# A change to a kernel

A Trainium2 kernel in raw Bass. Each change is traced through the code before it is run; then its result is given, and at the end why.

## The inputs

From the reference program:

~~~python
kernel_name = 'mk_gnn_preln_d4_gnn_r32_dc3f7c'
~~~

The reference program's inputs, by name, type and shape:

~~~text
x: float32 [50000, 96]
src: int32 [50000]
dst: int32 [50000]
edge_attr_32: float32 [50000, 32]
edge_attr_96: float32 [50000, 96]
edge_weight: float32 [50000]
L0_gnn_Wq: float32 [96, 96]
L0_gnn_bq: float32 [96]
L0_gnn_Wk: float32 [96, 96]
L0_gnn_bk: float32 [96]
L0_gnn_We: float32 [96, 96]
L0_gnn_be: float32 [96]
L0_gnn_Wv: float32 [96, 96]
L0_gnn_bv: float32 [96]
L1_gnn_mW1: float32 [128, 96]
L1_gnn_mb1: float32 [96]
L1_gnn_mW2: float32 [96, 96]
L1_gnn_mb2: float32 [96]
L1_gnn_gW1: float32 [128, 96]
L1_gnn_gb1: float32 [96]
L1_gnn_gW2: float32 [96, 1]
L1_gnn_gb2: float32 [1]
L1_gnn_uW1: float32 [192, 96]
L1_gnn_ub1: float32 [96]
L1_gnn_uW2: float32 [96, 96]
L1_gnn_ub2: float32 [96]
L1_gnn_ln_g: float32 [96]
L1_gnn_ln_b: float32 [96]
L3_gnn_W: float32 [96, 96]
L3_gnn_b: float32 [96]
~~~

## The kernel

This version passes the check below. Parts that the changes do not touch are left out, as marked.

~~~python
from contextlib import ExitStack
import concourse.bass as bass
from concourse import mybir
P = 128
N = 50000
D = 96
HEADS = 8
HD = D // HEADS
ED = 32
CH = -(-N // (P * 8)) * 8
J = 8
NB = CH // J
PAIRS = NB // 2
PER = [PAIRS + 1, PAIRS]
K = 4
HALF = J // 2
OF = [len(range(h, NB, K)) for h in range(K)]
GB = K
ROWS = P * CH
# ... lines 20 to 22 left out
CHS = CH + J
SLOTS = P * CHS
# ... lines 25 to 32 left out
WP = 2
KW = 2 * D + WP
TURN = 8 * P
# ... lines 36 to 41 left out
I32 = mybir.dt.int32
# ... lines 43 to 48 left out
    def __init__(self, eng, sem, per_step=0):
        self.eng, self.sem, self.per_step = eng, sem, per_step
        self.first, self.base, self.n = 0, 0, 0
    def loop(self):
        self.first, self.n = self.n, 0
    def step(self, index):
        self.base, self.n = index * self.per_step + self.first, 0
    def add(self, ins):
        ins.then_inc(self.sem, 1)
        self.n += 1
    def settle(self):
        self.eng.wait_ge(self.sem, self.base + self.n)
    def do(self, ins):
        self.add(ins)
        self.settle()
    def end(self):
        assert self.n == self.per_step, (self.n, self.per_step)
class Stream:
    def __init__(self, pair):
        self.pair, self.base = pair, [0] * K
    def __getitem__(self, h):
        return self.pair[h]
    def wait(self, eng, h, count):
        eng.wait_ge(self.pair[h], count + self.base[h])
# ... lines 73 to 75 left out
def after(eng, sem, count):
    if isinstance(count, int) and count < 1:
        return
    eng.wait_ge(sem, count)
# ... lines 80 to 87 left out
    last = (total - 1 + min(min(lags), 0)) // K
# ... lines 89 to 114 left out
def program(nc, x, src, dst, edge_attr_32, edge_attr_96, edge_weight,
            Wq, bq, Wk, bk, We, be, Wv, bv,
            mW1, mb1, mW2, mb2, gW1, gb1, gW2, gb2, uW1, ub1, uW2, ub2, ln_g, ln_b, W3, b3, out):
    V, A, T, G = nc.vector, nc.scalar, nc.tensor, nc.gpsimd
# ... lines 119 to 121 left out
    kv_t = dram("kv_t", ROWS, KW)
    hd_t = dram("hd_t", ROWS, D)
    e_t = dram("e_t", ROWS, D)
    xd_t = dram("xd_t", ROWS, D)
    hT_t = dram("hT_t", D, NB * TURN)
    h1_t = dram("h1_t", ROWS + SLOTS, D)
# ... lines 128 to 137 left out
    x_tail = dram("x_tail", CH, D)
# ... lines 139 to 141 left out
    with outer:
        def sb(name, shape, dt=F32, ctx=outer):
            return ctx.enter_context(nc.sbuf_tensor(name, shape, dt))
        def ps(name, shape, ctx):
            return ctx.enter_context(nc.psum_tensor(name, shape, F32))
        s_stream = [Stream([nc.alloc_semaphore(name=f"gathered{k}_{h}") for h in range(K)]) for k in range(3)]
        s_single = nc.alloc_semaphore(name="gathered_single")
        of_pass, stale = [], []
        def sem(name):
            of_pass.append(nc.alloc_semaphore(name=name))
            return of_pass[-1]
        def hand_over():
            for s in stale:
                nc.release_semaphore(s)
            stale[:] = of_pass
            of_pass.clear()
        def clear_stale(sp):
            for s in stale:
                sp.sem_clear(s)
        def sems(name):
            return [sem(f"{name}_{h}") for h in range(2)]
        def quad(name):
            return [sem(f"{name}_{h}") for h in range(K)]
        def cols(t, b):
            return t[:, bass.ds(b * J, J)]
        def rows_of(table, first, b):
            return table[first:first + ROWS, :].rearrange("(p j) d -> p j d", p=P)[:, bass.ds(b * J, J), :]
        def slots_of(table, first, b):
            return table[first:first + SLOTS, :].rearrange("(p j) d -> p j d", p=P)[:, bass.ds(b * J, J), :]
        def turned_of(table, b):
            return table[:, bass.ds(b * TURN, TURN)]
        def begun(count, run):
            return lambda b, n, h: None if isinstance(b, int) and b < count else run(b, n, h)
        def edges_only(run):
            return lambda b, n, h: None if isinstance(b, int) and b == NB else run(b, n, h)
        def load_padded(eng, tile, whole, tail, b, done):
            v = whole[0:FULL * CH, :].rearrange("(p j) d -> p j d", j=CH)
            c = bass.ds(b * J, J)
            eng.dma_start(tile[0:SPLIT], v[0:SPLIT, c, :]).then_inc(done, 16)
            eng.dma_start(tile[SPLIT:FULL], v[SPLIT:FULL, c, :]).then_inc(done, 16)
            eng.dma_start(tile[FULL:P], tail.rearrange("(a j) d -> a j d", a=1)[:, c, :]).then_inc(done, 16)
        def load_column(eng, tile, vec, first, done):
            v = vec[first:first + FULL * CH].rearrange("(p j) -> p j", j=CH)
            rest = vec[first + FULL * CH:N].rearrange("(a j) -> a j", a=1)
            eng.dma_start(tile[0:SPLIT], v[0:SPLIT]).then_inc(done, 16)
            eng.dma_start(tile[SPLIT:FULL], v[SPLIT:FULL]).then_inc(done, 16)
            eng.dma_start(tile[FULL:P, 0:N - first - FULL * CH], rest).then_inc(done, 16)
        ident = sb("ident", [P, P])
        B = sb("B", [P, P])
# ... lines 191 to 206 left out
        s_turn_v, s_turn_p, s_turn_s = (nc.alloc_semaphore(name=f"{e}_turns") for e in ("vector", "pool", "sync"))
        s_w = sem("weights_loaded")
        weight_loads = []
# ... lines 210 to 219 left out
        r_rows = weight("r_rows", [(0, 1, 0, D, row(ln_g)), (0, 1, D, 2 * D, row(ln_b)),
                                   (0, 1, 2 * D, 3 * D, row(b3))], 3 * D, 1, outer)
        r_all = sb("r_all", [P, 3, D])
        nodes = outer.enter_context(ExitStack())
        dst_i = sb("dst_i", [P, CH], I32, nodes)
        w_kvq = weight("w_kvq", [(0, D, 0, D, Wk), (0, D, D, 2 * D, Wv), (0, D, 2 * D, 3 * D, Wq),
# ... lines 226 to 230 left out
        w_m2 = weight("w_m2", [(0, D, 0, D, mW2), (D, D + 1, 0, D, row(mb2))], D)
        w_g2 = weight("w_g2", [(0, D, 0, 1, gW2), (D, D + 1, 0, 1, row(gb2))], 1)
        w_ua = weight("w_ua", [(0, D, 0, D, uW1[0:D, :]), (D, D + 1, 0, D, row(ub1))], D)
        w_ub = weight("w_ub", [(0, D, 0, D, uW1[D:2 * D, :])], D, D)
# ... lines 235 to 238 left out
        w_mu = sb("w_mu", [D + 1, D], F32, nodes)
# ... lines 240 to 247 left out
        def ln_stats(dve, own, b, xin, st, mv, s_mv, w=J):
# ... lines 249 to 256 left out
            last.then_inc(s_mv, 1)
        def ln_root(act, b, mv, rn, s_mv, s_sd):
            after(act, s_mv, b + 1)
            A.activation(rn[:, 2, :], mv[:, :, 1], ACT.Sqrt, bias=eps[:]).then_inc(s_sd, 1)
        def ln_scale(dve, own, b, mv, rn, s_sd, s_rn):
            after(dve, s_sd, b + 1)
            own.do(V.reciprocal(rn[:, 0, :], rn[:, 2, :]))
            V.scalar_tensor_tensor(out=rn[:, 1, :], in0=mv[:, :, 0], scalar=-1.0, in1=rn[:, 0, :],
                                   op0=ALU.mult, op1=ALU.mult).then_inc(s_rn, 1)
# ... lines 266 to 275 left out
        def ln_norm(act, b, xin, to, rn, s_rn, func, w=J):
# ... lines 277 to 280 left out
        def gather_rows(act, n, h, index, b, s_ix, s_free):
            s_free.wait(act, h, 16 * J * n)
            A.copy(idx_s[:, h, :], cols(index, b)).then_inc(s_ix, 1)
        def gathers(table, to, h, done):
            G.sem_inc(s_turn_p)
# ... lines 286 to 293 left out
        def scan_step(dve, own, h, w, g, S, slots=2, s_s=None, done=None):
            for j in range(J):
                before = S[:, (h - 1) % slots, J - 1, 0:w] if j == 0 else S[:, h % slots, j - 1, 0:w]
                own.add(V.scalar_tensor_tensor(out=S[:, h % slots, j, 0:w], in0=before, scalar=scan_s[:, h, j, 0:1],
                                               in1=g[:, j, 0:w], op0=ALU.mult, op1=ALU.add))
                last = V.scalar_tensor_tensor(out=F[:, 0:w], in0=g[:, j, 0:w], scalar=scan_s[:, h, j, 1:2],
                                              in1=F[:, 0:w], op0=ALU.mult, op1=ALU.add)
                if j < J - 1 or s_s is None:
                    own.add(last)
                else:
                    last.then_inc(s_s, 1)
# ... lines 305 to 350 stand in the diff
                    for to, a in weight_loads:
                        sp.dma_start(to, a).then_inc(s_w, 16)
                    sp.wait_ge(s_zero, 1)
                    for tail, whole, w in ((x_tail, x, D), (e96_tail, edge_attr_96, D), (e32_tail, edge_attr_32, ED)):
                        sp.dma_start(tail[0:TAIL, :], whole[FULL * CH:N, :]).then_inc(s_tail, 16)
                        sp.dma_start(tail[TAIL:TAIL + 96, :], zeros[0:96, 0:w]).then_inc(s_tail, 16)
# ... lines 357 to 362 stand in the diff
                    pool.wait_ge(s_iota, 1)
                    G.affine_select(out=ident[:], in_=ident[:], compare_op=ALU.not_equal, fill=1.0, base=0,
                                    pattern=[[-1, P]], channel_multiplier=1).then_inc(s_iota, 1)
                    G.memset(tri[:], 1.0).then_inc(s_iota, 1)
                    pool.wait_ge(s_iota, 3)
                    G.affine_select(out=tri[:], in_=tri[:], compare_op=ALU.is_gt, fill=0.0, base=0,
                                    pattern=[[1, P]], channel_multiplier=-1).then_inc(s_iota, 1)
# ... lines 370 to 388 stand in the diff
                    V.memset(dst_i[:], NONE).then_inc(s_pad, 1)
                    V.memset(nxt_i[:], NONE).then_inc(s_pad, 1)
                    V.memset(src_i[:], 0).then_inc(s_pad, 1)
                    V.memset(wts[:], 0.0).then_inc(s_pad, 1)
                    V.memset(zeros[:], 0.0).then_inc(s_zero, 1)
                    own.add(V.memset(ones[:], 1.0))
                    own.add(V.memset(eps[:], EPS))
                    own.add(V.memset(dg[:], 1.0))
# ... lines 397 to 405 stand in the diff
                    own.do(V.tensor_copy(last_f[:], last_i[:]))
                    own.settle()
                    V.tensor_scalar(diag[:], ident[:], dst_f[:, 0:1], None, ALU.mult).then_inc(s_diag, 1)
                    own.add(V.tensor_tensor(m[:, 1:CH], dst_f[:, 1:CH], dst_f[:, 0:CH - 1], ALU.is_equal))
                    own.do(V.tensor_scalar(fm[:], dst_f[:], dst_f[:, 0:1], None, ALU.is_equal))
                    own.add(V.tensor_tensor_scan(cnt[:], m[:], ones[:], 0.0, ALU.mult, ALU.add))
                    own.do(V.tensor_tensor_scan(wsum[:], m[:], wts[:], 0.0, ALU.mult, ALU.add))
# ... lines 413 to 422 stand in the diff
                                                   op0=ALU.mult, op1=ALU.add))
                    own.add(V.reduce_sum(seen[:, 0:1], fm[:], AX))
                    own.do(V.tensor_tensor(tmp[:], fm[:], wts[:], ALU.mult))
                    own.add(V.reduce_sum(seen[:, 1:2], tmp[:], AX))
                    own.add(V.tensor_scalar(dg[:, 0:CH], cnt[:], 1.0, None, ALU.add))
                    own.do(V.tensor_scalar(wd[:, 0:CH], wsum[:], 1.0, None, ALU.add))
                    own.add(V.scalar_tensor_tensor(out=at_f[:], in0=seen[:, 0:1], scalar=-1.0, in1=row_f[:, 0:1],
                                                   op0=ALU.add, op1=ALU.add))
                    own.add(V.scalar_tensor_tensor(out=dg[:, CH:CH + 1], in0=seen[:, 0:1], scalar=1.0,
                                                   in1=carry[:, 0:1], op0=ALU.add, op1=ALU.add))
                    own.do(V.scalar_tensor_tensor(out=wd[:, CH:CH + 1], in0=seen[:, 1:2], scalar=1.0,
                                                  in1=carry[:, 1:2], op0=ALU.add, op1=ALU.add))
                    own.add(V.tensor_copy(idx_f[:], at_f[:]))
                    V.tensor_scalar(root[:], wd[:], 1e-30, None, ALU.max).then_inc(s_r, 1)
# ... lines 437 to 453 left out
                    own.add(V.tensor_copy(scan[:, :, 0], m[:]))
                    own.add(V.tensor_copy(scan[:, :, 1], fm[:]))
                    own.do(V.tensor_copy(scan[:, :, 2], wts[:]))
                    own.do(V.tensor_scalar(tmp[:], nxt_f[:], -1.0, 1.0, ALU.mult, ALU.add))
                    own.do(V.tensor_tensor(nxt_f[:], tmp[:], fm[:], ALU.mult))
                    own.do(V.reduce_sum(cz[:], nxt_f[:], AX))
                    own.do(V.tensor_scalar(cz[:], cz[:], -FAR, FAR, ALU.mult, ALU.add))
                    own.do(V.tensor_tensor(tmp[:], tmp[:], nxt_f[:], ALU.subtract))
                    own.do(V.tensor_scalar(tmp[:], tmp[:], -FAR, FAR, ALU.mult, ALU.add))
                    own.add(V.memset(out_e[:, CH:CHS], NONE))
                    own.do(V.tensor_tensor(tmp[:], tmp[:], dst_f[:], ALU.add))
# ... lines 465 to 586 stand in the diff
                    def stats(b, n, h):
                        dve.wait_ge(s_x[h], 48 * (n + 1))
                        s_g.wait(dve, h, 16 * J * (n + 1))
                        after(dve, s_rn, b - 3)
                        own1.step(b)
                        for s in range(2):
                            for j in range(J):
                                last = V.bn_stats(st[:, h, s * J + j, :], xs[:, h, s, j, :])
                        own1.do(last)
                        own1.end()
                        dve.sem_inc(s_turn_v)
                        for j in range(2 * J):
                            last = V.bn_aggr(mv[:, h, j, :], st[:, h, j, :])
                        last.then_inc(s_mv, 1)
                    def scale(b, n, h):
# ... lines 602 to 604 left out
                    def copy(b, n, h):
                        dve.wait_ge(s_st[h], 32 * n)
                        for i in range(4):
                            after(dve, s_kf, 4 * b + i + 1)
                            V.tensor_copy(kv[:, h, 2 * i:2 * i + 2, WP:KW], kb[i][:]).then_inc(s_kd, 1)
# ... lines 610 to 612 left out
        with ExitStack() as p0:
# ... lines 614 to 616 left out
            hT = sb("d1_hT", [D, K, 2, 4 * P], F32, p0)
            uT = sb("d1_uT", [D + 1, 2, 2, 4 * P], F32, p0)
            h0 = sb("d1_h0", [P, K, J, D], F32, p0)
            xs = sb("d1_x", [P, K, J, D], F32, p0)
# ... lines 621 to 624 left out
            st = sb("d1_st", [P, 2, J, 6], F32, p0)
            mv = sb("d1_mv", [P, K, 2, J, 2], F32, p0)
            rn = sb("d1_rn", [P, K, 4, 2, J], F32, p0)
# ... lines 628 to 632 left out
            s_ea, s_ht, s_h0, s_x, s_se, s_st, s_sc = (
                quad("d1_ea_in"), quad("d1_turned_in"), quad("d1_h0_in"), quad("d1_x_in"),
                quad("d1_e_stored"), quad("d1_stored"), s_stream[0])
            s_te, s_tc, s_eo, s_ee, s_pu, s_ut, s_po, s_hs = map(sems, (
                "d1_te_full", "d1_te_copied", "d1_eo_full", "d1_e_ready", "d1_pu_full", "d1_gelu",
                "d1_po_full", "d1_h_ready"))
            s_sl, s_one, s_mv, s_rn, s_ln, s_x2, s_mv2, s_y0 = map(sem, (
                "d1_slots", "d1_ones", "d1_stats", "d1_scale", "d1_ln_ready", "d1_x2_ready", "d1_stats2",
                "d1_y0_ready"))
            s_own1, s_own2, s_own3, s_own4 = map(sem, (
                "d1_vector_stats", "d1_vector_scale", "d1_vector_x2", "d1_vector_stats2"))
            with nc.Block() as block:
                @block.sync
                def _(sp):
                    def load(b, n, h):
                        after(sp, s_te[0], b - 3)
                        after(sp, s_te[1], b - 3)
                        load_padded(sp, ea[:, h], edge_attr_96, e96_tail, b, s_ea[h])
                    def load_turned(b, n, h):
                        after(sp, s_pu[0], b - 3)
                        after(sp, s_pu[1], b - 3)
                        sp.sem_inc(s_turn_s)
                        sp.dma_start(hT[:, h].rearrange("d g e -> d (g e)"), turned_of(hT_t, b)
                                     ).then_inc(s_ht[h], 16)
                    def load_h0(b, n, h):
                        after(sp, s_hs[0], b - 3)
                        after(sp, s_hs[1], b - 3)
                        sp.sem_inc(s_turn_s)
                        sp.dma_start(h0[:, h], rows_of(h1_t, 0, b)).then_inc(s_h0[h], 16)
# ... lines 662 to 664 left out
                    def store_e(b, n, h):
                        after(sp, s_ee[0], b + 1)
                        after(sp, s_ee[1], b + 1)
                        sp.sem_inc(s_turn_s)
                        sp.dma_start(rows_of(e_t, 0, b), ee[:, h]).then_inc(s_se[h], 16)
                    def store(b, n, h):
                        after(sp, s_y0, b + 1)
                        sp.sem_inc(s_turn_s)
                        sp.dma_start(rows_of(x2n_t, 0, b), x2[:, h]).then_inc(s_st[h], 16)
                        sp.dma_start(rows_of(y_t, Y_STATIC, b), y0[:, h]).then_inc(s_st[h], 16)
                    skewed(sp, (6, store_e), (2, load_x), (-2, load), (7, store), (0, load_h0), (-2, load_turned))
                    clear_stale(sp)
                    for h in range(K):
                        sp.wait_ge(s_se[h], 16 * OF[h])
                        sp.wait_ge(s_st[h], 32 * OF[h])
                @block.gpsimd
                def _(pool):
# ... lines 682 to 692 left out
                    for h in range(K):
                        s_sc.wait(pool, h, 16 * J * OF[h])
                @block.tensor
                def _(pe):
                    pe.wait_ge(s_one, 2)
                    def turn(g):
# ... lines 699 to 733 left out
                def _(act):
                    def slots(b, n, h):
                        s_sc.wait(act, h, 16 * J * n)
                        A.copy(idx_s[:, h, :], cols(seg_i, b)).then_inc(s_sl, 1)
                        A.copy(seg_s[:, h], cols(seg, b)).then_inc(s_sl, 1)
                    def turned(g):
                        def run(b, n, h):
                            after(act, s_eo[g], b - 1)
                            after(act, s_te[g], b + 1)
                            A.copy(eaT[0:D, h % 2, g, :], te[g][0:D, :]).then_inc(s_tc[g], 1)
# ... lines 744 to 751 left out
                    def evict(g):
                        def run(b, n, h):
                            act.wait_ge(s_se[h], 16 * n)
                            after(act, s_eo[g], b + 1)
                            A.copy(ee[:, h, 4 * g:4 * g + 4, :], eo[g][:]).then_inc(s_ee[g], 1)
                        return run
                    def norm(b, n, h):
                        after(act, s_x2, b - 3)
                        after(act, s_rn, b + 1)
                        for j in range(J):
                            last = A.activation(ln[:, h, j, :], hs[:, h, j, :], ACT.Identity,
                                                scale=rn[:, h, 0, 0, j:j + 1], bias=rn[:, h, 1, 0, j:j + 1])
                        last.then_inc(s_ln, 1)
                    def norm2(b, n, h):
                        act.wait_ge(s_st[h], 32 * n)
                        after(act, s_rn, b + 2)
                        k = (h + 1) % K
                        for j in range(J):
                            last = A.activation(y0[:, h, j, :], x2[:, h, j, :], ACT.Relu,
                                                scale=rn[:, k, 0, 1, j:j + 1], bias=rn[:, k, 1, 1, j:j + 1])
# ... lines 772 to 775 left out
                def _(dve):
# ... lines 777 to 780 left out
                    V.memset(eaT[D:D + 1], 1.0).then_inc(s_one, 1)
# ... lines 782 to 796 left out
                    def scale(b, n, h):
# ... lines 798 to 824 left out
        with ExitStack() as p1:
            gk = sb("e0_kv", [P, K, J, KW], F32, p1)
            ee = sb("e0_e", [P, K, J, D], F32, p1)
            xs = sb("e0_x", [P, K, J, D], F32, p1)
# ... lines 829 to 837 left out
            hh = sb("e0_h", [P, K, J, D], F32, p1)
            hT = sb("e0_hT", [D + 1, 2, 2, 4 * P], F32, p1)
# ... lines 840 to 843 left out
            st = sb("e0_st", [P, J, 6], F32, p1)
            mv = sb("e0_mv", [P, K, J, 2], F32, p1)
            rn = sb("e0_rn", [P, K, 3, J], F32, p1)
            td = [ps(f"e0_td{g}", [P, 4 * P], p1) for g in range(2)]
            qb = [ps(f"e0_qb{g}", [P, 4 * D], p1) for g in range(2)]
            tp = [ps(f"e0_tp{g}", [P, 4 * P], p1) for g in range(2)]
            ub = [ps(f"e0_ub{g}", [P, 4, D], p1) for g in range(2)]
            pc = qb[0][:, 0:WZ]
            s_hd, s_e, s_x, s_g, s_ss, s_sh = (
                quad("e0_hd_in"), quad("e0_e_in"), quad("e0_x_in"), s_stream[0], quad("e0_sums_stored"),
                quad("e0_h_stored"))
            s_td, s_dc, s_qf, s_qk, s_tp, s_tc, s_uf, s_uc, s_sb, s_su = map(sems, (
                "e0_td_full", "e0_td_copied", "e0_q_full", "e0_q_by_k", "e0_tp_full", "e0_tp_copied", "e0_u_full",
                "e0_u_ready", "e0_xb_stored", "e0_u_stored"))
            s_ix, s_ms, s_pe, s_ke, s_rs, s_sc, s_ex, s_rd, s_s, s_rz, s_ho, s_x1, s_xb, s_mv, s_sd, s_rn, s_h = map(sem, (
# ... lines 859 to 861 left out
            s_own1, s_own2, s_own3, s_own4, s_v, s_cr, s_x0, s_one = map(sem, (
# ... lines 863 to 866 left out
            with nc.Block() as block:
                @block.sync
                def _(sp):
# ... lines 870 to 892 left out
                    def store_h(b, n, h):
                        after(sp, s_h, b + 1)
                        sp.sem_inc(s_turn_s)
                        sp.dma_start(slots_of(h1_t, ROWS, b), hh[:, h]).then_inc(s_sh[h], 16)
# ... lines 897 to 912 left out
                    def step(b, n, h):
                        after(pool, s_ix, b + 1)
                        after(pool, s_rd, b - 3)
                        after(pool, s_pe, b - 3)
                        gathers(kv_t, lambda j: gk[:, h, j, :], h, s_g[h])
# ... lines 918 to 970 left out
                    def slots(b, n, h):
                        gather_rows(act, n, h, src_i, b, s_ix, s_g)
# ... lines 973 to 991 left out
                    def norm(b, n, h):
                        after(act, s_tp[0], b - 3)
                        after(act, s_tp[1], b - 3)
                        act.wait_ge(s_sh[h], 16 * n)
                        ln_norm(act, b, x1[:, h], hh[:, h], rn[:, h], s_rn, ACT.Relu, tiles(b, J)).then_inc(s_h, 1)
# ... lines 997 to 1077 left out
                    def add(b, n, h):
                        dve.wait_ge(s_x[h], 16 * (n + 1))
                        after(dve, s_h, b - 3)
                        after(dve, s_xb, b - 3)
                        V.tensor_tensor(x1[:, h], ho[:], xs[:, h], ALU.add).then_inc(s_x1, 1)
# ... lines 1083 to 1167 left out
                    def load(b, n, h):
                        after(sp, s_tp, 2 * b - 6)
                        load_padded(sp, xe[:, h, :, 0:ED], edge_attr_32, e32_tail, b, s_e[h])
# ... lines 1171 to 1200 left out
                    def step(b, n, h):
                        after(pool, s_ix, b + 1)
                        after(pool, s_tp, 2 * b - 6)
                        gathers(h1_t, lambda j: xe[:, h, j, ED:ED + D], h, s_g[h])
# ... lines 1205 to 1280 left out
                    def slots(b, n, h):
                        gather_rows(act, n, h, row_e, b, s_ix, s_g)
# ... lines 1283 to 1322 left out
                    def norm(b, n, h):
                        after(act, s_x2, b - 3)
                        ln_norm(act, b, hs[:, h], ln[:, h], rn[:, h], s_rn, ACT.Identity, tiles(b, J)).then_inc(s_ln, 1)
# ... lines 1326 to 1500 left out
                    def load(b, n, h):
                        after(sp, s_x3, b - 3)
                        sp.sem_inc(s_turn_s)
                        sp.dma_start(xn[:, h], rows_of(x2n_t, 0, b)).then_inc(s_xn[h], 16)
                        sp.dma_start(yn[:, h], rows_of(y_t, Y_STATIC, b)).then_inc(s_xn[h], 16)
# ... lines 1506 to 1544 left out
                def _(pool):
                    def step(b, n, h):
                        after(pool, s_ix, b + 1)
                        after(pool, s_ss, b - 3)
                        gathers(y_t[0:Y_ROWS[1], :], lambda j: g_[:, h, j, :], h, s_g[h])
                    skewed(pool, (0, step))
# ... lines 1551 to 1561 left out
                    def add(b, n, h):
                        after(pe, s_ss, b + 1)
                        for g in range(2):
                            last = T.matmul(pu[h % 2][g][:], ident[:], S[:, h % 2, 4 * g:4 * g + 4, :], start=False, stop=True)
                        last.then_inc(s_up, 1)
# ... lines 1567 to 1586 left out
                    def slots(b, n, h):
                        gather_rows(act, n, h, row_y[1], b, s_ix, s_g)
                        after(act, s_ss, b - 3)
                        A.copy(scan_s[:, h], cols(scan, b)).then_inc(s_ms, 1)
# ... lines 1591 to 1604 left out
                    def norm(b, n, h):
                        after(act, s_tp, 2 * b - 2)
                        ln_norm(act, b, x3[:, h], h3[:, h % 2], rn[:, h], s_rn, ACT.Relu).then_inc(s_h, 1)
                    def turned(b, n, h):
                        after(act, s_pz, 2 * b - 2)
                        for g in range(2):
                            after(act, s_tp, 2 * b + 1 + g)
                            A.copy(hT[:, h % 2, g, :], tp[g][0:D, :]).then_inc(s_tc, 1)
# ... lines 1613 to 1795 left out
                        def slots(b, n, h):
                            s_g.wait(act, h, gathered(r, n, h))
                            A.copy(idx_s[:, h, :], cols(row_y[odd], b)).then_inc(s_ix, 1)
                            after(act, s_ss, r * NB + b - 3)
                            A.copy(scan_s[:, h], cols(scan, b)).then_inc(s_ix, 1)
# ... lines 1801 to 1876 left out
                    def load(b, n, h):
                        after(sp, s_up, b - 3)
                        sp.dma_start(yo[:, h], slots_of(y_t, Y_SLOTS[0], b)).then_inc(s_ld[h], 16)
                        sp.dma_start(cs[:, h], slots_of(c_t, 0, b)).then_inc(s_ld[h], 16)
# ... lines 1881 to 1896 left out
                    def step(b, n, h):
                        after(pool, s_ix, b + 1)
                        after(pool, s_ss, b - 3)
                        gathers(y_t[0:Y_ROWS[0], :], lambda j: g_[:, h, j, :], h, s_g[h])
# ... lines 1901 to 1937 left out
                    def slots(b, n, h):
                        s_g.wait(act, h, 16 * J * n)
                        A.copy(idx_s[:, h, :], cols(row_y[0], b)).then_inc(s_ix, 1)
                        after(act, s_ss, b - 3)
                        A.copy(scan_s[:, h], cols(scan, b)).then_inc(s_ms, 1)
# ... lines 1943 to 1949 left out
                    def norm(b, n, h):
                        after(act, s_tp, 2 * b - 2)
                        ln_norm(act, b, x3[:, h], h3[:, h % 2], rn[:, h], s_rn, ACT.Relu, tiles(b, J)).then_inc(s_h, 1)
# ... lines 1953 to 2035 left out
                    def step(b, n, h):
                        after(pool, s_ix, b + 1)
                        after(pool, s_gw, b - 3)
                        gathers(z_t, lambda j: g_[:, h, j, :], h, s_g[h])
# ... lines 2040 to 2079 left out
                    def slots(b, n, h):
                        s_g.wait(act, h, 16 * J * n)
                        A.copy(idx_s[:, h, :], cols(row_e, b)).then_inc(s_ix, 1)
                        after(act, s_ss, b - 3)
                        A.copy(scan_s[:, h], cols(scan, b)).then_inc(s_ms, 1)
# ... lines 2085 to 2154 left out
~~~

## The check

Each version is built for the chip and then run in the instruction-level simulator with its race detector on. The run must end, and the outputs must be finite and agree with the reference within bounds. A version can fail by a data race, a semaphore race, a deadlock, NaN or inf, wrong values, a read of memory that it has not written, or a refusal by the build. The simulator fills memory that was never written with NaN and refuses most reads of bytes that still belong to an earlier tile.

## Change 1, to the kernel above

~~~diff
--- before.py
+++ after.py
@@ -305,46 +305,63 @@
                 own.settle()
             if s_s is not None:
                 dve.wait_ge(s_s, done)
-        with ExitStack() as ph:
-            nxt_i = sb("nxt_i", [P, CH], I32, ph)
-            dst_f = sb("dst_f", [P, CH], F32, ph)
-            nxt_f = sb("nxt_f", [P, CH], F32, ph)
-            wts = sb("wts", [P, CH], F32, ph)
-            m = sb("m", [P, CH], F32, ph)
-            fm = sb("fm", [P, CH], F32, ph)
-            ones = sb("ones", [P, CH], F32, ph)
-            cnt = sb("cnt", [P, CH], F32, ph)
-            wsum = sb("wsum", [P, CH], F32, ph)
-            row_i = sb("row_i", [P, CH], I32, ph)
-            row_f = sb("row_f", [P, CH], F32, ph)
-            slot_i = sb("slot_i", [P, CH], I32, ph)
-            slot_f = sb("slot_f", [P, CH], F32, ph)
-            last_i = sb("last_i", [P, 1], I32, ph)
-            last_f = sb("last_f", [P, 1], F32, ph)
-            tmp = sb("tmp", [P, CH], F32, ph)
-            diag = sb("diag", [P, P], F32, ph)
-            tri = sb("tri", [P, P], F32, ph)
-            ends = sb("ends", [P, 2], F32, ph)
-            carry = sb("carry", [P, 2], F32, ph)
-            cz = sb("cz", [P, 1], F32, ph)
-            dg = sb("dg", [P, CHS], F32, ph)
-            wd = sb("wd", [P, CHS], F32, ph)
-            root = sb("root", [P, CHS], F32, ph)
-            t2 = sb("t2", [P, CHS], F32, ph)
-            seen = sb("seen", [P, 2], F32, ph)
-            at_f = sb("at_f", [P, 1], F32, ph)
-            p_first = ps("p_first", [P, P], ph)
-            p_carry = ps("p_carry", [P, 2], ph)
+        with ExitStack() as p0:
+            nxt_i = sb("nxt_i", [P, CH], I32, p0)
+            dst_f = sb("dst_f", [P, CH], F32, p0)
+            nxt_f = sb("nxt_f", [P, CH], F32, p0)
+            wts = sb("wts", [P, CH], F32, p0)
+            m = sb("m", [P, CH], F32, p0)
+            fm = sb("fm", [P, CH], F32, p0)
+            ones = sb("ones", [P, CH], F32, p0)
+            cnt = sb("cnt", [P, CH], F32, p0)
+            wsum = sb("wsum", [P, CH], F32, p0)
+            row_i = sb("row_i", [P, CH], I32, p0)
+            row_f = sb("row_f", [P, CH], F32, p0)
+            slot_i = sb("slot_i", [P, CH], I32, p0)
+            slot_f = sb("slot_f", [P, CH], F32, p0)
+            last_i = sb("last_i", [P, 1], I32, p0)
+            last_f = sb("last_f", [P, 1], F32, p0)
+            tmp = sb("tmp", [P, CH], F32, p0)
+            diag = sb("diag", [P, P], F32, p0)
+            tri = sb("tri", [P, P], F32, p0)
+            ends = sb("ends", [P, 2], F32, p0)
+            carry = sb("carry", [P, 2], F32, p0)
+            cz = sb("cz", [P, 1], F32, p0)
+            dg = sb("dg", [P, CHS], F32, p0)
+            wd = sb("wd", [P, CHS], F32, p0)
+            root = sb("root", [P, CHS], F32, p0)
+            t2 = sb("t2", [P, CHS], F32, p0)
+            seen = sb("seen", [P, 2], F32, p0)
+            at_f = sb("at_f", [P, 1], F32, p0)
             s_pad, s_in, s_tail = sem("padding_set"), sem("edges_loaded"), sem("tails_written")
             s_iota, s_zero, s_v, s_diag, s_pf = (sem("iotas"), sem("zeros_set"), sem("graph_vector"),
                                                  sem("diag_ready"), sem("first_broadcast"))
             s_b, s_pc, s_bc = sem("b_and_ends"), sem("carry_summed"), sem("rows_broadcast")
             s_r, s_q = sem("degrees_ready"), sem("degree_roots")
+            s_dl, s_dst = sem("targets_loaded"), sem("target_rows_ready")
+            xs = sb("n0_x", [P, K, 2, J, D], F32, p0)
+            hh = sb("n0_h", [P, K, 2, J, D], F32, p0)
+            hT = sb("n0_hT", [D + 1, K, 2, 4 * P], F32, p0)
+            kv = sb("n0_kv", [P, K, J, KW], F32, p0)
+            st = sb("n0_st", [P, K, 2 * J, 6], F32, p0)
+            mv = sb("n0_mv", [P, K, 2 * J, 2], F32, p0)
+            rn = sb("n0_rn", [P, K, 3, 2 * J], F32, p0)
+            w_m2T = sb("n0_w_m2T", [D, D + 1], F32, p0)
+            tp = [[ps(f"n0_tp{k}{g}", [P, 4 * P], p0) for g in range(2)] for k in range(2)]
+            kb = [ps(f"n0_kb{k}", [P, 2, 2 * D], p0) for k in range(4)]
+            s_x, s_g, s_st, s_sh, s_sx = (quad("n0_x_in"), s_stream[0], quad("n0_stored"), quad("n0_h_stored"),
+                                          quad("n0_own_stored"))
+            s_ix, s_mv, s_sd, s_rn, s_h, s_tp, s_tc, s_kf, s_kd, s_one = map(sem, (
+                "n0_rows_set", "n0_stats", "n0_root", "n0_scale", "n0_h_ready", "n0_tp_full", "n0_tp_copied",
+                "n0_kv_full", "n0_kv_copied", "n0_ones"))
+            s_own1, s_own2, s_kz, s_wf, s_wc = map(sem, (
+                "n0_vector_stats", "n0_vector_scale", "n0_pointers_zeroed", "n0_weights_full", "n0_weights_copied"))
+            p_first, p_carry = kb[0][:, 0, 0:P], kb[1][:, 0, 0:2]
             with nc.Block() as block:
                 @block.sync
                 def _(sp):
                     sp.wait_ge(s_pad, 4)
-                    load_column(sp, dst_i, dst, 0, s_in)
+                    load_column(sp, dst_i, dst, 0, s_dl)
                     load_column(sp, nxt_i, dst, 1, s_in)
                     load_column(sp, src_i, src, 0, s_in)
                     load_column(sp, wts, edge_weight, 0, s_in)
@@ -357,6 +374,33 @@
                         sp.dma_start(tail[TAIL + 96:CH, :], zeros[0:CH - TAIL - 96, 0:w]).then_inc(s_tail, 16)
                     sp.wait_ge(s_tail, 16 * 9)
                     sp.wait_ge(s_w, 16 * len(weight_loads))
+                    def load(b, n, h):
+                        after(sp, s_h, b - 3)
+                        load_padded(sp, xs[:, h, 0], x, x_tail, b, s_x[h])
+                    def store_own(b, n, h):
+                        s_g.wait(sp, h, 16 * J * (n + 1))
+                        sp.sem_inc(s_turn_s)
+                        sp.dma_start(rows_of(xd_t, 0, b), xs[:, h, 1]).then_inc(s_sx[h], 16)
+                    def store_h(b, n, h):
+                        after(sp, s_h, b + 1)
+                        sp.sem_inc(s_turn_s)
+                        sp.dma_start(rows_of(h1_t, 0, b), hh[:, h, 0]).then_inc(s_sh[h], 16)
+                        sp.dma_start(rows_of(hd_t, 0, b), hh[:, h, 1]).then_inc(s_sh[h], 16)
+                    def store_turned(b, n, h):
+                        after(sp, s_tc, 2 * b + 2)
+                        sp.sem_inc(s_turn_s)
+                        sp.dma_start(turned_of(hT_t, b), hT[0:D, h].rearrange("d g e -> d (g e)")
+                                     ).then_inc(s_st[h], 16)
+                    def store_kv(b, n, h):
+                        after(sp, s_kd, 4 * b + 4)
+                        sp.sem_inc(s_turn_s)
+                        sp.dma_start(rows_of(kv_t, 0, b), kv[:, h]).then_inc(s_st[h], 16)
+                    skewed(sp, (1, store_own), (3, store_turned), (2, store_h), (4, store_kv), (-2, load))
+                    clear_stale(sp)
+                    for h in range(K):
+                        sp.wait_ge(s_sx[h], 16 * OF[h])
+                        sp.wait_ge(s_sh[h], 32 * OF[h])
+                        sp.wait_ge(s_st[h], 32 * OF[h])
                 @block.gpsimd
                 def _(pool):
                     G.memset(ident[:], 0.0).then_inc(s_iota, 1)
@@ -370,19 +414,81 @@
                     G.iota(row_i[:], [[1, CH]], base=0, channel_multiplier=CH).then_inc(s_iota, 1)
                     G.iota(slot_i[:], [[1, CH]], base=ROWS, channel_multiplier=CHS).then_inc(s_iota, 1)
                     G.iota(last_i[:], [[1, 1]], base=ROWS + CH, channel_multiplier=CHS).then_inc(s_iota, 1)
-                    pool.wait_ge(s_w, 16 * len(weight_loads))
-                    G.partition_broadcast(r_all[:].rearrange("p a d -> p (a d)"), r_rows[:]).then_inc(s_bc, 1)
+                    pool.wait_ge(s_iota, 7)
+                    def step(b, n, h):
+                        after(pool, s_ix, b + 1)
+                        after(pool, s_h, b - 3)
+                        pool.wait_ge(s_sx[h], 16 * n)
+                        gathers(x, lambda j: xs[:, h, 1, j, :], h, s_g[h])
+                        if isinstance(b, int) and b == K - 1:
+                            pool.wait_ge(s_one, 1)
+                            pool.wait_ge(s_w, 16 * len(weight_loads))
+                            G.partition_broadcast(r_all[:].rearrange("p a d -> p (a d)"), r_rows[:]).then_inc(s_bc, 1)
+                        if isinstance(b, int) and b == 0:
+                            G.memset(hT[D:D + 1], 1.0).then_inc(s_one, 1)
+                    skewed(pool, (0, step))
                 @block.tensor
                 def _(pe):
                     pe.wait_ge(s_diag, 1)
-                    T.matmul(p_first[:], ones[:, 0:P], diag[:], start=True, stop=True).then_inc(s_pf, 1)
+                    T.matmul(p_first, ones[:, 0:P], diag[:], start=True, stop=True).then_inc(s_pf, 1)
                     pe.wait_ge(s_b, 1)
-                    T.matmul(p_carry[:], B[:], ends[:], start=True, stop=True).then_inc(s_pc, 1)
+                    T.matmul(p_carry, B[:], ends[:], start=True, stop=True).then_inc(s_pc, 1)
+                    pe.wait_ge(s_w, 16 * len(weight_loads))
+                    pe.wait_ge(s_iota, 7)
+                    T.transpose(kb[3][0:D, 0, 0:D + 1], w_m2[:], ident[0:D + 1, 0:D + 1]).then_inc(s_wf, 1)
+                    pe.wait_ge(s_wc, 1)
+                    T.matmul(kb[3][0:D + 1, 1, 0:D], w_m2T[:], w_ub[:], start=True, stop=True).then_inc(s_wf, 1)
+                    pe.wait_ge(s_wc, 2)
+                    def turn(b, n, h):
+                        after(pe, s_h, b + 1)
+                        for g in range(2):
+                            after(pe, s_tc, 2 * b + g - 3)
+                            for j in range(4):
+                                last = T.transpose(tp[h % 2][g][0:D, j * P:(j + 1) * P], hh[:, h, 0, 4 * g + j, :],
+                                                   ident[:])
+                            last.then_inc(s_tp, 1)
+                    def product(b, n, h):
+                        for i in range(4):
+                            after(pe, s_tc, 2 * b + i // 2 + 1)
+                            after(pe, s_kd, 4 * b + i - 3)
+                            for j in range(2 * i, 2 * i + 2):
+                                last = T.matmul(kb[i][:, j % 2, :], hT[:, h, j // 4, j % 4 * P:(j % 4 + 1) * P],
+                                                w_kvq[:, 0:2 * D], start=True, stop=True)
+                            last.then_inc(s_kf, 1)
+                    pe.wait_ge(s_one, 1)
+                    skewed(pe, (4, product), (3, turn))
                 @block.scalar
                 def _(act):
+                    def slots(b, n, h):
+                        gather_rows(act, n, h, dst_i, b, s_ix, s_g)
+                    act.wait_ge(s_dst, 1)
+                    for b in range(K):
+                        slots(b, 0, b)
                     act.wait_ge(s_r, 1)
                     A.activation(kc_e[:, :, 2], dg[:], ACT.Sqrt).then_inc(s_q, 1)
                     A.activation(root[:], root[:], ACT.Sqrt).then_inc(s_q, 1)
+                    act.wait_ge(s_wf, 1)
+                    A.copy(w_m2T[:], kb[3][0:D, 0, 0:D + 1]).then_inc(s_wc, 1)
+                    act.wait_ge(s_wf, 2)
+                    A.mul(w_mu[:], kb[3][0:D + 1, 1, 0:D], 0.5).then_inc(s_wc, 1)
+                    def norm(b, n, h):
+                        after(act, s_tp, 2 * b - 6)
+                        act.wait_ge(s_sh[h], 32 * n)
+                        after(act, s_rn, b + 1)
+                        for s in range(2):
+                            for j in range(J):
+                                c = slice(s * J + j, s * J + j + 1)
+                                last = A.activation(hh[:, h, s, j, :], xs[:, h, s, j, :], ACT.Relu,
+                                                    scale=rn[:, h, 0, c], bias=rn[:, h, 1, c])
+                        last.then_inc(s_h, 1)
+                    def turned(b, n, h):
+                        after(act, s_kf, 4 * b - 12)
+                        act.wait_ge(s_st[h], 32 * n)
+                        for g in range(2):
+                            after(act, s_tp, 2 * b + g + 1)
+                            A.copy(hT[0:D, h, g, :], tp[h % 2][g][0:D, :]).then_inc(s_tc, 1)
+                    skewed(act, (-2, begun(K, slots)), (3, turned), (2, norm), (1, lambda b, n, h: ln_root(
+                        act, b, mv[:, h], rn[:, h], s_mv, s_sd)))
                 @block.vector
                 def _(dve):
                     own = Own(dve, s_v)
@@ -397,9 +503,13 @@
                     own.add(V.memset(wd[:], 1.0))
                     own.add(V.memset(m[:, 0:1], 0.0))
                     own.add(V.memset(seg[:], 0.0))
-                    dve.wait_ge(s_in, 16 * 12)
+                    dve.wait_ge(s_dl, 16 * 3)
+                    own.do(V.tensor_copy(dst_f[:], dst_i[:]))
+                    own.do(V.tensor_scalar(tmp[:], dst_f[:], float(N), None, ALU.is_lt))
+                    own.do(V.tensor_tensor(tmp[:], tmp[:], dst_f[:], ALU.mult))
+                    V.tensor_copy(dst_i[:], tmp[:]).then_inc(s_dst, 1)
+                    dve.wait_ge(s_in, 16 * 9)
                     dve.wait_ge(s_iota, 7)
-                    own.add(V.tensor_copy(dst_f[:], dst_i[:]))
                     own.add(V.tensor_copy(nxt_f[:], nxt_i[:]))
                     own.add(V.tensor_copy(row_f[:], row_i[:]))
                     own.add(V.tensor_copy(slot_f[:], slot_i[:]))
@@ -413,10 +523,10 @@
                     own.add(V.tensor_copy(ends[:, 0:1], cnt[:, CH - 1:CH]))
                     own.add(V.tensor_copy(ends[:, 1:2], wsum[:, CH - 1:CH]))
                     dve.wait_ge(s_pf, 1)
-                    own.do(V.tensor_scalar(B[:], p_first[:], dst_f[:, CH - 1:CH], None, ALU.is_equal))
+                    own.do(V.tensor_scalar(B[:], p_first, dst_f[:, CH - 1:CH], None, ALU.is_equal))
                     V.tensor_tensor(B[:], B[:], tri[:], ALU.mult).then_inc(s_b, 1)
                     dve.wait_ge(s_pc, 1)
-                    own.do(V.tensor_copy(carry[:], p_carry[:]))
+                    own.do(V.tensor_copy(carry[:], p_carry))
                     own.add(V.scalar_tensor_tensor(out=cnt[:], in0=fm[:], scalar=carry[:, 0:1], in1=cnt[:],
                                                    op0=ALU.mult, op1=ALU.add))
                     own.add(V.scalar_tensor_tensor(out=wsum[:], in0=fm[:], scalar=carry[:, 1:2], in1=wsum[:],
@@ -465,122 +575,6 @@
                     own.add(V.tensor_copy(out_e[:, 0:CH], tmp[:]))
                     own.do(V.tensor_tensor(cz[:], cz[:], dst_f[:, 0:1], ALU.add))
                     own.do(V.tensor_copy(out_e[:, CH:CH + 1], cz[:]))
-                    own.do(V.tensor_scalar(tmp[:], dst_f[:], float(N), None, ALU.is_lt))
-                    own.do(V.tensor_tensor(tmp[:], tmp[:], dst_f[:], ALU.mult))
-                    own.do(V.tensor_copy(dst_i[:], tmp[:]))
-        hand_over()
-        with ExitStack() as p0:
-            xs = sb("n0_x", [P, K, 2, J, D], F32, p0)
-            hh = sb("n0_h", [P, K, 2, J, D], F32, p0)
-            hT = sb("n0_hT", [D + 1, K, 2, 4 * P], F32, p0)
-            kv = sb("n0_kv", [P, K, J, KW], F32, p0)
-            st = sb("n0_st", [P, K, 2 * J, 6], F32, p0)
-            mv = sb("n0_mv", [P, K, 2 * J, 2], F32, p0)
-            rn = sb("n0_rn", [P, K, 3, 2 * J], F32, p0)
-            w_m2T = sb("n0_w_m2T", [D, D + 1], F32, p0)
-            tp = [[ps(f"n0_tp{k}{g}", [P, 4 * P], p0) for g in range(2)] for k in range(2)]
-            kb = [ps(f"n0_kb{k}", [P, 2, 2 * D], p0) for k in range(4)]
-            s_x, s_g, s_st, s_sh, s_sx = (quad("n0_x_in"), s_stream[0], quad("n0_stored"), quad("n0_h_stored"),
-                                          quad("n0_own_stored"))
-            s_ix, s_mv, s_sd, s_rn, s_h, s_tp, s_tc, s_kf, s_kd, s_one = map(sem, (
-                "n0_rows_set", "n0_stats", "n0_root", "n0_scale", "n0_h_ready", "n0_tp_full", "n0_tp_copied",
-                "n0_kv_full", "n0_kv_copied", "n0_ones"))
-            s_own1, s_own2, s_kz, s_wf, s_wc = map(sem, (
-                "n0_vector_stats", "n0_vector_scale", "n0_pointers_zeroed", "n0_weights_full", "n0_weights_copied"))
-            with nc.Block() as block:
-                @block.sync
-                def _(sp):
-                    def load(b, n, h):
-                        after(sp, s_h, b - 3)
-                        load_padded(sp, xs[:, h, 0], x, x_tail, b, s_x[h])
-                    def store_own(b, n, h):
-                        s_g.wait(sp, h, 16 * J * (n + 1))
-                        sp.sem_inc(s_turn_s)
-                        sp.dma_start(rows_of(xd_t, 0, b), xs[:, h, 1]).then_inc(s_sx[h], 16)
-                    def store_h(b, n, h):
-                        after(sp, s_h, b + 1)
-                        sp.sem_inc(s_turn_s)
-                        sp.dma_start(rows_of(h1_t, 0, b), hh[:, h, 0]).then_inc(s_sh[h], 16)
-                        sp.dma_start(rows_of(hd_t, 0, b), hh[:, h, 1]).then_inc(s_sh[h], 16)
-                    def store_turned(b, n, h):
-                        after(sp, s_tc, 2 * b + 2)
-                        sp.sem_inc(s_turn_s)
-                        sp.dma_start(turned_of(hT_t, b), hT[0:D, h].rearrange("d g e -> d (g e)")
-                                     ).then_inc(s_st[h], 16)
-                    def store_kv(b, n, h):
-                        after(sp, s_kd, 4 * b + 4)
-                        sp.sem_inc(s_turn_s)
-                        sp.dma_start(rows_of(kv_t, 0, b), kv[:, h]).then_inc(s_st[h], 16)
-                    skewed(sp, (1, store_own), (3, store_turned), (2, store_h), (4, store_kv), (-2, load))
-                    clear_stale(sp)
-                    for h in range(K):
-                        sp.wait_ge(s_sx[h], 16 * OF[h])
-                        sp.wait_ge(s_sh[h], 32 * OF[h])
-                        sp.wait_ge(s_st[h], 32 * OF[h])
-                @block.gpsimd
-                def _(pool):
-                    def step(b, n, h):
-                        after(pool, s_ix, b + 1)
-                        after(pool, s_h, b - 3)
-                        pool.wait_ge(s_sx[h], 16 * n)
-                        gathers(x, lambda j: xs[:, h, 1, j, :], h, s_g[h])
-                        if isinstance(b, int) and b == 0:
-                            G.memset(hT[D:D + 1], 1.0).then_inc(s_one, 1)
-                    skewed(pool, (0, step))
-                @block.tensor
-                def _(pe):
-                    T.transpose(kb[3][0:D, 0, 0:D + 1], w_m2[:], ident[0:D + 1, 0:D + 1]).then_inc(s_wf, 1)
-                    pe.wait_ge(s_wc, 1)
-                    T.matmul(kb[3][0:D + 1, 1, 0:D], w_m2T[:], w_ub[:], start=True, stop=True).then_inc(s_wf, 1)
-                    pe.wait_ge(s_wc, 2)
-                    def turn(b, n, h):
-                        after(pe, s_h, b + 1)
-                        for g in range(2):
-                            after(pe, s_tc, 2 * b + g - 3)
-                            for j in range(4):
-                                last = T.transpose(tp[h % 2][g][0:D, j * P:(j + 1) * P], hh[:, h, 0, 4 * g + j, :],
-                                                   ident[:])
-                            last.then_inc(s_tp, 1)
-                    def product(b, n, h):
-                        for i in range(4):
-                            after(pe, s_tc, 2 * b + i // 2 + 1)
-                            after(pe, s_kd, 4 * b + i - 3)
-                            for j in range(2 * i, 2 * i + 2):
-                                last = T.matmul(kb[i][:, j % 2, :], hT[:, h, j // 4, j % 4 * P:(j % 4 + 1) * P],
-                                                w_kvq[:, 0:2 * D], start=True, stop=True)
-                            last.then_inc(s_kf, 1)
-                    pe.wait_ge(s_one, 1)
-                    skewed(pe, (4, product), (3, turn))
-                @block.scalar
-                def _(act):
-                    def slots(b, n, h):
-                        gather_rows(act, n, h, dst_i, b, s_ix, s_g)
-                    for b in range(2):
-                        slots(b, 0, b)
-                    act.wait_ge(s_wf, 1)
-                    A.copy(w_m2T[:], kb[3][0:D, 0, 0:D + 1]).then_inc(s_wc, 1)
-                    act.wait_ge(s_wf, 2)
-                    A.mul(w_mu[:], kb[3][0:D + 1, 1, 0:D], 0.5).then_inc(s_wc, 1)
-                    def norm(b, n, h):
-                        after(act, s_tp, 2 * b - 6)
-                        act.wait_ge(s_sh[h], 32 * n)
-                        after(act, s_rn, b + 1)
-                        for s in range(2):
-                            for j in range(J):
-                                c = slice(s * J + j, s * J + j + 1)
-                                last = A.activation(hh[:, h, s, j, :], xs[:, h, s, j, :], ACT.Relu,
-                                                    scale=rn[:, h, 0, c], bias=rn[:, h, 1, c])
-                        last.then_inc(s_h, 1)
-                    def turned(b, n, h):
-                        after(act, s_kf, 4 * b - 12)
-                        act.wait_ge(s_st[h], 32 * n)
-                        for g in range(2):
-                            after(act, s_tp, 2 * b + g + 1)
-                            A.copy(hT[0:D, h, g, :], tp[h % 2][g][0:D, :]).then_inc(s_tc, 1)
-                    skewed(act, (-2, begun(2, slots)), (3, turned), (2, norm), (1, lambda b, n, h: ln_root(
-                        act, b, mv[:, h], rn[:, h], s_mv, s_sd)))
-                @block.vector
-                def _(dve):
                     own1, own2 = Own(dve, s_own1, 1), Own(dve, s_own2, 1)
                     V.memset(kv[:], 0.0).then_inc(s_kz, 1)
                     dve.wait_ge(s_kz, 1)
~~~

### Trace

1. The hunks in order.
 - Hunk 1 renames `ph` to `p0`. It keeps the graph buffers alive beside `xs, hh, hT, kv, st, mv, rn, w_m2T`, and adds `s_dl`, `s_dst`. `p_first` and `p_carry` become views of `kb[0]` and `kb[1]`. The `dst_i` load now counts on `s_dl`.
 - Hunk 2 appends the node pass's sync program.
 - Hunk 3 puts the pool steps after the iotas, moves the broadcast to `b == K - 1`, merges the tensor and scalar programs, and hoists `K` slots instead of 2.
 - Hunk 4 has the vector engine fix `dst_i` early.
 - Hunk 5 changes the view spelling.
 - Hunk 6 deletes the old late fix of `dst_i`, one `hand_over()` and one block boundary.

2. Space. CH = 392, CHS = 400, NB = 49. The graph buffers hold 14 tiles of 1568 B, 4 of 1600 B, two of 512 B and small ones, about 29.5 KB. The node buffers are 24576 + 24576 + 16384 + 24832 + 1536 + 512 + 768 + 388 = 93572 B. Together that is about 123 KB against roughly 208 KiB usable. The outer total is partly left out; the printed outer tiles are under 2 KB each, so no overflow shows. PSUM has four `tp` of 2 KiB and four `kb` of 1536 B, one bank each: 8, as the old node pass had. The separate `p_first` and `p_carry` tensors are gone.

3. Semaphores. `of_pass` for the merged pass holds about 16 graph names (with `s_w`) plus 16 in quads and 15 single, 47 in all. The next pass adds 52, and 16 are permanent. That is below the 256 on the core, of which some are reserved. `clear_stale(sp)` now finds `stale` empty, and the later hand-over carries all 47. No name of the graph part (`s_v`, `s_b`, `s_r`, ...) is rebound by the node list.

4. Load counts. `load_column` issues three DMAs. `dst_i` gives 48 on `s_dl`, awaited as `16 * 3`. Three other columns give 144 on `s_in`, awaited as `16 * 9`. The padding memsets precede them by `sp.wait_ge(s_pad, 4)`.

5. `dst_i` content. The order is `dst_f` from raw `dst_i`, settled; `tmp` = (dst_f < N), settled; `tmp *= dst_f`, settled; `V.tensor_copy(dst_i[:], tmp[:]).then_inc(s_dst, 1)`. `dst_f` keeps the padding value for the graph arithmetic, and `dst_i` gets 0 at padding, exactly what the deleted lines gave at the end. Might some graph step read raw `dst_i` later? None printed does; lines 437 to 453 are left out. The scalar engine reads it only past `act.wait_ge(s_dst, 1)`.

6. `tmp` after that copy. Its next printed writer is `own.do(V.tensor_tensor(tmp[:], fm[:], wts[:], ALU.mult))`, on the same vector queue. This is a read followed by a write. The vector engine passes `dve.wait_ge(s_pf, 1)`, which the tensor engine reaches only through `s_diag`, issued behind the copy. Later settles follow as well, so there is no stale read to find.

7. `dst_f` is no longer in the later group, yet `diag`, `m` and `fm` read it. Its `own.do` completed long before. `ones`, `dg`, `wd` and `m[:, 0:1]` were added ahead of that settle, so they are covered too.

8. `kb[0]`. The tensor engine writes `p_first`; vector reads it into `B` with `own.do`, then increments `s_b`. The tensor engine passes `pe.wait_ge(s_b, 1)`, and only much later does `product(0)` write `kb[0]`. Ordered.

9. `kb[1]` is harder. `product` for b=0, i=1 has `after(pe, s_kd, -2)`, which is no wait at all. What holds it behind `own.do(V.tensor_copy(carry[:], p_carry))`? Vector increments `s_r` after that settled copy. Scalar waits `s_r` before the Sqrt pair, then `s_wf`, then increments `s_wc`. The tensor engine has `pe.wait_ge(s_wc, 1)` and `2` before any product. The chain vector → scalar → tensor holds, so neither bank collision nor overwrite occurs.

10. `kb[3]`. The transpose reads `w_m2` and `ident`, now guarded by `s_w` and `s_iota` ≥ 7. The copy, matmul and mul alternate through `s_wf` and `s_wc` up to 2. `kb[2]` has no earlier use. `start=True` matmuls clear bank bits only for groups already finished.

11. Deadlock hunt. Scalar waits `s_dst` (vector, which needs only `s_dl`), sets slots 0..3 (`s_ix` = 4), then waits `s_r`. Vector needs `s_pf` and `s_pc`, and before those the tensor engine waits only on `s_diag` and `s_b`. Then tensor waits `s_w` (sync's loads) and `s_wf`/`s_wc` alternate with scalar. `s_one` comes from the pool after gather 0, which needs `s_ix` ≥ 1. If hidden vector lines wait on `s_q`, scalar supplies it right after `s_r`.

12. Pool at b=3 waits `s_ix` ≥ 4, supplied by the hoisted four slots; `s_h` ≥ 0 is skipped; `s_sx[3]` ≥ 0 holds; then `s_one` and `s_w`. Nothing here needs node statistics, so even a hidden wait on `s_bc` would be met. With only 2 slots hoisted this would have hung on scalar's later work; `range(K)` avoids it.

13. Is `b` a Python int at 3 for `skewed(pool, (0, step))`? The body of `skewed` is partly left out. The old `b == 0` hook worked, and stages are grouped by K with static `h`, which points to the whole round 0..3 being unrolled. Likewise `begun(K, slots)` must skip 0..3. Scalar's stage of lag 3 forces steps below 3 to be unrolled, and slot 3 falls at step 1. Slots(4) then runs at step 2 and waits `s_g[0]` ≥ 128.

14. Sync. `load` reads `x_tail` after `s_tail` ≥ 144, nine DMAs. The node stores wait on the same semaphores as in the removed block, and their final waits stay. The only printed lines on `s_turn_*` are increments; the rest of `gathers` is left out.

15. Middle trip b=20, h=0, n=5. `load` waits `s_h` ≥ 17, so block 16 of slot 0 is consumed. Pool waits `s_h` ≥ 17 and `s_sx[0]` ≥ 80. Last trip b=48, n=12: `s_sx[0]` ends at 208 = 16·13 = `16 * OF[0]`. These match. `kv` is zeroed and awaited through `s_kz` before any copy, and `hT` row 96 has `s_one` before products.

16. Weighing. The riskiest new access is `product(0)` writing `kb[1]` over `p_carry`, closed by `pe.wait_ge(s_wc, 2)` behind scalar's `s_r` wait. Residual doubt lies in `skewed`'s unrolling, hidden uses of `dst_i`, and the unseen space total. The forecast is a pass.

Verdict before the run: it passes the check (chance of passing: 85 in 100).

### Result

The version passed the check.

## Why change 1 passed

A near version failed with a data race:

~~~text
RaceCondition: Serialization hazard (Pool instruction with Q7 core 6 writing SBUF partitions 96-111 then Pool instruction with Q7 core 0 writing SBUF partitions 96-111): the earlier instruction is Pool instruction #12 and engine Pool is only synchronized with Pool instructions through #8 when the current instruction issues; two Q7 cores both reading, or both writing, the same 16 SBUF partitions at the same time can corrupt data and hang the Pool engine (seen on trn2 hardware). Make the Pool engine wait for the earlier instruction's completion before it issues the current one.
Earlier instruction:
[cut]
~~~

From that version to this one:

~~~diff
--- before.py
+++ after.py
@@ -415,4 +415,5 @@
                     G.iota(slot_i[:], [[1, CH]], base=ROWS, channel_multiplier=CHS).then_inc(s_iota, 1)
                     G.iota(last_i[:], [[1, 1]], base=ROWS + CH, channel_multiplier=CHS).then_inc(s_iota, 1)
+                    pool.wait_ge(s_iota, 7)
                     def step(b, n, h):
                         after(pool, s_ix, b + 1)
@@ -421,4 +422,5 @@
                         gathers(x, lambda j: xs[:, h, 1, j, :], h, s_g[h])
                         if isinstance(b, int) and b == K - 1:
+                            pool.wait_ge(s_one, 1)
                             pool.wait_ge(s_w, 16 * len(weight_loads))
                             G.partition_broadcast(r_all[:].rearrange("p a d -> p (a d)"), r_rows[:]).then_inc(s_bc, 1)
~~~

The riskiest place is the pool queue. The change puts `G.memset(hT[D:D + 1], 1.0)` behind the iotas in one block, and moves `G.partition_broadcast` behind that memset.

The deciding rule comes from the message: two Q7 cores must not write the same 16 partitions unless the pool has waited for the earlier instruction. Cores count from the operand's start partition. D is 96, so core 0 serves the memset, while core 6 serves partitions 96-111 of a tile starting at 0. The skill's GPSIMD page agrees that consecutive Pool instructions are no barrier between cores.

The near version last waited for its own instructions at `pool.wait_ge(s_iota, 3)`. Four instructions follow it: the second `affine_select` and three iotas. That fits "#12" against "through #8", so the pair is likely the `last_i` iota, then the memset. Here `pool.wait_ge(s_iota, 7)` covers all seven increments.

The mirror pair is the memset on core 0, then the broadcast writing `r_all` on all partitions, with core 6 on 96-111. `pool.wait_ge(s_one, 1)` orders it. The near version lacked that too; its failure there is not run, because the first pair was met earlier.

In the earlier passing kernel the iotas and broadcast stood in one block and the memset in the next, so the block boundary kept them apart.

On a chip. No chip run of this version is shown, and a pass in the simulator leaves that open.

The trace in hindsight. The pass was reached without closing the real risk: no step compares Q7 cores. Step 10 uses `s_iota` only for the tensor engine, and steps 11 and 12 treat `s_one` only as a possible deadlock. Step 16 names `kb[1]` as riskiest; that ordering holds, but the near version's fault lay on the pool.

Step 12 is false in "With only 2 slots hoisted this would have hung". By step 13's own timing slot 3 falls at step 1, and slots 2 and 3 wait for no gather (n is 0), so the printed lines show no hang; not run.

Step 13 guesses the unrolling in `skewed`, whose body is left out. Steps 2 and 5 rest partly on unseen tiles and readers. The pass settles space, the unrolling and `dst_i` as far as the check reaches.

To carry over. When merging blocks puts Pool compute instructions with different start partitions next to each other, work out which Q7 core serves each 16-partition group, and look for a pool wait on the earlier instruction's completion.
